# A change to a kernel

A Trainium2 kernel in raw Bass. Each change is traced through the code before it is run; then its result is given, and at the end why.

## The inputs

From the reference program:

~~~python
kernel_name = 'mk_vit_tower_d1_tok_img768_r4_f0a727'
~~~

The reference program's inputs, by name, type and shape:

~~~text
x: float32 [64, 3, 224, 224]
L0_tok_W_lin: float32 [192, 768]
L0_tok_b_lin: float32 [192]
L0_tok_cls_token: float32 [1, 192]
L0_attn_qkv_weight: float32 [576, 192]
L0_attn_proj_weight: float32 [192, 192]
L0_ffn_gate_weight: float32 [8, 192]
L0_ffn_gate_bias: float32 [8]
L0_ffn_w1: float32 [8, 128, 192]
L0_ffn_w2: float32 [8, 192, 128]
L0_ffn_w3: float32 [8, 128, 192]
L0_ffn_sw1: float32 [128, 192]
L0_ffn_sw2: float32 [192, 128]
L0_ffn_sw3: float32 [128, 192]
~~~

## The kernel

This version passes the check below. Parts that the changes do not touch are left out, as marked.

~~~python
from contextlib import ExitStack
import concourse.bass as bass
from concourse import mybir
F32 = mybir.dt.float32
F16 = mybir.dt.float16
ACT = mybir.ActivationFunctionType
ALU = mybir.AluOpType
AX = mybir.AxisListType
IMAGES = 64
CHANNELS, SIDE, GRID = 3, 224, 14
PS = SIDE // GRID
PATCHES = GRID * GRID
TOKENS = PATCHES + 1
PCHUNKS = CHANNELS * PS * PS // 128
TR = 99
SLOTS = 2 * TR
KEYS = (TR - 1, TR)
C = 192
KC = C // 2
HEADS, D = 12, 16
PAIRS = HEADS // 2
QUAD = 4
QUADS = HEADS // QUAD
# ... lines 24 to 26 left out
VB = 32
EXPERTS, INTER = 8, 128
NE = EXPERTS + 1
EGROUPS = 4
TOTAL = IMAGES * TOKENS
LANES = 4
# ... lines 33 to 38 stand in the diff
SV = 16.0
SQ = 16.0
# ... lines 41 to 43 left out
HB = 8
def reached(value):
    return not isinstance(value, int) or value > 0
def settle(eng, settled):
    eng.sem_inc(settled, 1)
class Index:
    def __init__(self, i, c, unroll=UNROLL, limit=IMAGES):
        self.i, self.c, self.unroll, self.limit = i, c, unroll, limit
    def back(self, d):
        return Index(self.i, self.c - d, self.unroll, self.limit)
    @property
    def known(self):
        return isinstance(self.i, int)
    def active(self):
        return not self.known or 0 <= self.unroll * self.i + self.c < self.limit
    def times(self, per, plus=0):
        return self.i * (self.unroll * per) + (self.c * per + plus)
    def halves(self, per, plus=0):
        return self.i * (self.unroll // 2 * per) + (self.c // 2 * per + plus)
    def quarters(self, per, plus=0):
# ... lines 64 to 70 stand in the diff
        def sb(name, shape, dt=F32):
            return ctx.enter_context(nc.sbuf_tensor(name, shape, dt))
        def sem(name):
            return ctx.enter_context(nc.semaphore(name))
        with ExitStack() as passing:
            def sa(name, shape, dt=F32):
                return passing.enter_context(nc.sbuf_tensor(name, shape, dt))
            def stage(name, shape):
                return sa(name, shape)
            def split_pair(name, shape):
                return sb(name + "_hi", shape, F16), sb(name + "_lo", shape, F16)
            lin_hi, lin_lo = split_pair("lin", [128, PCHUNKS, C])
            qkv_hi, qkv_lo = split_pair("qkv", [128, 2, 3 * C])
            proj_hi, proj_lo = split_pair("proj", [128, 2, C])
            gate_hi, gate_lo = split_pair("gate", [128, 2, EXPERTS])
# ... lines 86 to 92 stand in the diff
            eps = sb("eps", [128, 1])
            minus_half = sb("minus_half", [128, LANES])
            eps_qk = sb("eps_qk", [128, 1])
            rows = MixtureRows(nc, hidden_dram, out, sem, sb, minus_half, gate_hi, gate_lo, gbias, bef4, bef8)
            lin_f = stage("lin_f", [128, PCHUNKS, C])
            qkv_f = stage("qkv_f", [128, 2, 3 * C])
            proj_f = stage("proj_f", [128, 2, C])
            gate_f = stage("gate_f", [128, 2, EXPERTS])
            w13_f = stage("w13_f", [128, 2, NE, 2, INTER])
# ... lines 102 to 112 stand in the diff
            h_rstd = sa("h_rstd", [TR, 2])
            h_lnvar = sa("h_lnvar", [TR, 2])
            xnorm = sa("xnorm", [TR, 2, 256])
            xT_hi = sa("xT_hi", [128, 2, SLOTS], F16)
            xT_lo = sa("xT_lo", [128, 2, SLOTS], F16)
            qk_sq = sa("qk_sq", [TR, 2 * HEADS, D])
            qk_var = sa("qk_var", [TR, 2 * HEADS])
            qk_lnvar = sa("qk_lnvar", [TR, 2 * HEADS])
            qk_rstd = sa("qk_rstd", [TR, 2 * HEADS])
# ... lines 122 to 133 left out
            h2 = [sa(f"h2{p}", [TR, 2, C]) for p in range(2)]
            phase_a(nc, xp, hidden_dram, sem, rows, locals())
        phase_b(nc, out, sem, sb, rows, locals())
def phase_a(nc, xp, hidden_dram, sem, rows, bufs):
    (weights, consts_a, consts_b, lin_f, qkv_f, proj_f, w13_f, w2_f, gate_f, qk_mean, minus_half,
     w13_hi, w13_lo, w2_hi, w2_lo, gate_hi, gate_lo) = (
# ... lines 140 to 151 stand in the diff
            return ctx.enter_context(nc.psum_tensor(name, shape, dt))
        ps_hid = ps("ps_hid", [128, 512])
        ps_qk = ps("ps_qk", [128, 512])
# ... lines 155 to 161 stand in the diff
        KFIRST = HEADS * HS + KSHIFT
        flat = [x[:].rearrange("p b e -> p (b e)") for x in qk_strips]
        strips = [x[:, D:D + 2 * HEADS * HS].rearrange("p (h e) -> p h e", e=HS) for x in flat]
        high_twice = [x[:, :, 0:2 * D].rearrange("p h (two d) -> p h two d", two=2) for x in strips]
        high_once = [x[:, :, 0:D].rearrange("p (b h) d -> p b h d", b=2) for x in strips]
        low_once = [x[:, :, 0:HEADS * HS].rearrange("p b (h e) -> p b h e", e=HS)[:, :, :, 0:D] for x in qk_strips]
# ... lines 168 to 173 left out
        consts_a_loaded, consts_b_loaded = sem("consts_a_loaded"), sem("consts_b_loaded")
# ... lines 175 to 177 left out
        piece_hi_done, piece_copied, pieces_split = sem("piece_hi_done"), sem("piece_copied"), sem("pieces_split")
        v_zeroed, consts_set = sem("v_zeroed"), sem("consts_set")
# ... lines 180 to 190 stand in the diff
        qkT_out, v_set, oT_out, onThi_done = sem("qkT_out"), sem("v_set"), sem("oT_out"), sem("onThi_done")
        h_done, stats_done, mv_done = sem("h_done"), sem("stats_done"), sem("mv_done")
# ... lines 193 to 195 left out
        rden_done, onorm_done, onTlo_done, h2_done = (
            sem("rden_done"), sem("onorm_done"), sem("onTlo_done"), sem("h2_done"))
        hln_done, hrstd_done, qkln_done, qkrstd_done = (
            sem("hln_done"), sem("hrstd_done"), sem("qkln_done"), sem("qkrstd_done"))
        def b_group(g):
            return Index(0, g, 2, rows.GROUPS_B)
        ps_gate = ps_hid[:, 2 * C:512]
        def run(step):
            for k in range(IMAGES + 5):
                step(Index(0, k))
# ... lines 206 to 216 stand in the diff
                image = hidden_dram[n.times(1)]
                sp.dma_start(image[1:TOKENS].rearrange("(t p) c -> p t c", t=2),
                             h2[p][0:TR - 1, :, :]).then_inc(h2_out[p], 16)
                sp.dma_start(image[0:1], h2[p][TR - 1:TR, 1, :]).then_inc(h2_out[p], 16)
            def load_weight(n):
                tile, dram = weights[n]
                sp.dma_start(tile[:], dram).then_inc(w_loaded[n], 16)
            def step(k):
                if k.c == 2:
                    for n in (W_13, W_2, W_GATE):
# ... lines 227 to 236 stand in the diff
                    for g in range(3):
# ... lines 238 to 251 stand in the diff
        def _(pe):
            def products(outs, lhs_hi, lhs_lo, rhs_hi, rhs_lo):
                pe.matmul(outs, lhs_hi[:, 0], rhs_hi[:, 0], start=True, stop=False)
                pe.matmul(outs, lhs_hi[:, 0], rhs_lo[:, 0], start=False, stop=False)
# ... lines 256 to 280 stand in the diff
                        last = pe.transpose(feat[:, k, t * TR:(t + 1) * TR], src[:, t, k * 128:(k + 1) * 128],
                                            id32[0:TR, 0:TR])
                last.then_inc(done, 1)
            def from_xT(outs, t, cols):
                s = slice(t * TR, (t + 1) * TR)
                return products(outs, xT_hi[:, :, s], xT_lo[:, :, s], qkv_hi[:, :, cols], qkv_lo[:, :, cols])
            def qk(n, t):
# ... lines 288 to 290 left out
                    pe.wait_ge(xThi_done, n.times(1, 1))
                    pe.wait_ge(xTlo_done, n.times(1, 1))
# ... lines 293 to 304 stand in the diff
                        pe.wait_ge(id16_set, 1)
                    pe.wait_ge(qklo_done, n.times(2, t + 1))
                if reached(n.times(4, 2 * t + w)):
                    pe.wait_ge(qkT_out, n.times(4, 2 * t + w))
                for b in range(CHUNKS):
                    last = pe.transpose(qkT_ps[:, b, :], flat[t][:, w * KFIRST + b * 128:w * KFIRST + b * 128 + 128],
                                        id16[0:TR, 0:TR])
                last.then_inc(qkT_done, 1)
            def scores(n, quad):
# ... lines 314 to 316 left out
                if reached(n.times(PAIRS, 2 * quad)):
                    pe.wait_ge(exp_done, n.times(PAIRS, 2 * quad))
                for m in range(2):
                    for place in range(QUAD):
                        rows = slice(HS * (place % 2), HS * (place % 2) + HS)
                        chunk = 2 * quad + place // 2
                        last = pe.matmul(sc[:, place, m, :], kT[p][rows, chunk, m * TR:(m + 1) * TR],
                                         qT[p][rows, chunk, :], start=True, stop=True)
                last.then_inc(sc_done, 1)
# ... lines 326 to 332 stand in the diff
                for m in range(2):
                    rows = slice(0, KEYS[m])
                    for place in range(QUAD):
                        last = pe.matmul(o_quad[VB * place:VB * place + VB, :], v[p][rows, m, QUAD * quad + place, :],
                                         prob[quad][rows, place, m, :], start=(m == 0), stop=(m == 1))
                last.then_inc(av_done, 1)
            def o_by_token(n, t, before, transposed):
                if t == 0:
                    pe.wait_ge(oT_out, n.times(QUADS, QUADS))
                    if before.active():
                        pe.wait_ge(h2_done, before.times(1, 1))
# ... lines 344 to 347 left out
                for q in range(QUADS):
                    last = pe.transpose(ps_mix[0:TR, q * 128:(q + 1) * 128], oT[n.mod(2)][:, q, t * TR:(t + 1) * TR],
                                        id32[:])
                last.then_inc(otok_done, 1)
            def project(n):
# ... lines 353 to 356 left out
                for t in range(2):
                    s = slice(t * TR, (t + 1) * TR)
                    last = products(tok[:, t, :], onT_hi[:, :, s], onT_lo[:, :, s], proj_hi, proj_lo)
                last.then_inc(proj_done, 1)
            def step(k):
                n1, n2, n3, n4, n5 = (k.back(d) for d in (1, 2, 3, 4, 5))
                if n4.active():
                    attend(n4, 1)
                if n2.active():
                    if n2.c == 0:
                        pe.wait_ge(consts_a_loaded, 16 * len(consts_a))
                    pe.wait_ge(xnorm_done, n2.times(2, 2))
                    if reached(n2.times(2)):
                        pe.wait_ge(qknorm_done, n2.times(2))
                    transpose_tokens(x_feat, xnorm, xT_done)
                if n3.active():
# ... lines 373 to 388 stand in the diff
                    pe.wait_ge(onorm_done, n5.times(2, 2))
                    transpose_tokens(o_feat, o_norm, onT_done)
                if n4.active():
                    attend(n4, 2)
                if n2.active():
# ... lines 394 to 396 left out
                if n3.active():
                    scores(n3, 1)
                    attend(n3, 0)
# ... lines 400 to 419 stand in the diff
            act.preload_act_table_set("natural_log_exp_and_others")
            def attention_weights():
                act.wait_ge(w_loaded[W_LIN], 16)
                act.activation(lin_hi[:], lin_f[:], ACT.Copy, scale=SW).then_inc(lin_hi_done, 1)
                act.wait_ge(w_centred, 4)
                act.activation(qkv_hi[:], qkv_f[:], ACT.Copy, scale=SW).then_inc(qkv_hi_done, 1)
                act.wait_ge(w_loaded[W_PROJ], 16)
                act.activation(proj_hi[:], proj_f[:], ACT.Copy, scale=SW).then_inc(proj_hi_done, 1)
            def mixture_piece(i):
                if i < NE:
                    if i == 0:
                        act.wait_ge(w_loaded[W_13], 16)
                    hi, f = w13_hi[:, :, i], w13_f[:, :, i]
                elif i < NE + NE // 3:
# ... lines 434 to 436 left out
                    hi, f = w2_hi[:, three], w2_f[:, three]
                else:
                    act.wait_ge(w_loaded[W_GATE], 16)
                    hi, f = gate_hi[:], gate_f[:]
                act.activation(hi, f, ACT.Copy, scale=SW).then_inc(piece_hi_done, 1)
# ... lines 442 to 448 stand in the diff
                if reached(n.times(2, t)):
                    act.wait_ge(qkvar_done, n.times(2, t))
                act.activation(qk_sq[:], qk_ps, ACT.Square, scale=1.0 / SS).then_inc(sq_done, 1)
            def h_rstds(n):
                act.wait_ge(mv_done, n.times(2, 2))
                act.activation(h_lnvar[:], meanvar[:, :, 1], ACT.Ln, bias=eps[0:TR]).then_inc(hln_done, 1)
                act.wait_ge(hln_done, n.times(1, 1))
                act.activation(h_rstd[:], h_lnvar[:], ACT.Exp, scale=-0.5).then_inc(hrstd_done, 1)
            def qk_rstds(n, t):
                act.wait_ge(qkvar_done, n.times(2, t + 1))
                act.activation(qk_lnvar[:], qk_var[:], ACT.Ln, bias=eps_qk[0:TR],
                               scale=(SS / SQ) ** 2 / D).then_inc(qkln_done, 1)
                act.wait_ge(qkln_done, n.times(2, t + 1))
                act.activation(qk_rstd[:], qk_lnvar[:], ACT.Exp, scale=-0.5).then_inc(qkrstd_done, 1)
            def qT_copy(n, t):
                act.wait_ge(qkT_done, n.times(4, 2 * t + 1))
                if t == 0:
                    if reached(n.times(QUADS, -QUADS)):
                        act.wait_ge(sc_done, n.times(QUADS, -QUADS))
                act.activation(qT[n.mod(2)][:, :, t * TR:(t + 1) * TR], qkT_ps, ACT.Copy).then_inc(qkT_out, 1)
            def oT_copy(n, quad):
                act.wait_ge(av_done, n.times(QUADS, quad + 1))
# ... lines 471 to 473 left out
                act.activation(oT[n.mod(2)][:, quad, :], o_quad, ACT.Copy).then_inc(oT_out, 1)
# ... lines 475 to 488 left out
            def step(k):
                n1, n2, n3, n4, n5 = (k.back(d) for d in (1, 2, 3, 4, 5))
# ... lines 491 to 535 left out
        def _(dve):
# ... lines 537 to 544 left out
            def attention_weights():
                dve.wait_ge(w_loaded[W_QKV], 16)
                for k in range(2):
                    qk = qkv_f[:, k, 0:2 * C].rearrange("p (h d) -> p h d", d=D)
                    dve.tensor_reduce(qk_mean[:, k, :], qk, AX.X, ALU.add).then_inc(w_centred, 1)
                dve.wait_ge(w_centred, 2)
                dve.tensor_scalar(qk_mean[:], qk_mean[:], 1.0 / D, None, ALU.mult).then_inc(w_centred, 1)
                dve.wait_ge(w_centred, 3)
                for k in range(2):
                    qk = qkv_f[:, k, 0:2 * C].rearrange("p (h d) -> p h d", d=D)
                    mean = qk_mean[:, k, :].unsqueeze(2).broadcast_to([128, 2 * HEADS, D])
                    last = dve.tensor_tensor(qk, qk, mean, ALU.subtract)
                last.then_inc(w_centred, 1)
# ... lines 558 to 561 left out
            def mixture_piece(i):
                dve.wait_ge(piece_hi_done, i + 1)
                if i < NE:
                    hi, lo, f = w13_hi[:, :, i], w13_lo[:, :, i], w13_f[:, :, i]
                    remainder(lo[:, 0], hi[:, 0], f[:, 0])
                    dve.tensor_copy(lo[0:64, 1, 0, :], hi[0:64, 1, 0, :])
                    dve.tensor_copy(lo[64:128, 1, 1, :], hi[64:128, 1, 1, :]).then_inc(piece_copied, 1)
                    dve.wait_ge(piece_copied, i + 1)
                    remainder(hi[64:128, 1], hi[64:128, 1], f[64:128, 1]).then_inc(pieces_split, 1)
                elif i < NE + NE // 3:
                    three = slice(3 * (i - NE), 3 * (i - NE) + 3)
# ... lines 573 to 601 stand in the diff
                dve.wait_ge(stats_done, n.times(2, 2))
                settle(dve, settled)
                for t in range(2):
                    dve.bn_aggr(meanvar[:, t, :], stats[:, t, :]).then_inc(mv_done, 1)
            def norm_hidden(n, t):
                if t == 0:
                    dve.wait_ge(hrstd_done, n.times(1, 1))
                    if reached(n.times(1)):
                        dve.wait_ge(xT_done, n.times(1))
                dve.tensor_scalar(xnorm[:, t, 0:C], h[n.mod(HB)][:, t, :], meanvar[:, t, 0:1],
                                  h_rstd[:, t:t + 1], ALU.subtract, ALU.mult)
                dve.tensor_scalar(xnorm[:, t, C:256], h[n.mod(HB)][:, t, 128:C], meanvar[:, t, 0:1],
                                  h_rstd[:, t:t + 1], ALU.subtract, ALU.mult).then_inc(xnorm_done, 1)
            def xT_out(n):
                dve.wait_ge(xThi_done, n.times(1, 1))
                dve.scalar_tensor_tensor(out=xT_lo[:], in0=x_feat, scalar=SX, in1=xT_hi[:],
                                         op0=ALU.mult, op1=ALU.subtract).then_inc(xTlo_done, 1)
            def qk_variance(n, t):
                dve.wait_ge(sq_done, n.times(2, t + 1))
                dve.tensor_reduce(qk_var[:], qk_sq[:], AX.X, ALU.add).then_inc(qkvar_done, 1)
            def qk_normalise(n, t):
# ... lines 623 to 625 left out
                dve.tensor_tensor(qk_norm[t][:], qk_ps,
                                  qk_rstd[:].unsqueeze(2).broadcast_to([TR, 2 * HEADS, D]),
                                  ALU.mult).then_inc(qknorm_done, 1)
            def kT_copy(n, t):
                dve.wait_ge(qkT_done, n.times(4, 2 * t + 2))
                if t == 0:
# ... lines 632 to 644 stand in the diff
                dve.reciprocal(o_rden[:, t, :], o_tok[:, :, D]).then_inc(rden_done, 1)
                dve.wait_ge(rden_done, n.times(2, t + 1))
                if reached(n.times(1)):
                    dve.wait_ge(onT_done, n.times(1))
                for first, heads in ((0, HEADS), (C, HEADS - 8)):
                    last = dve.tensor_tensor(
# ... lines 651 to 653 left out
                last.then_inc(onorm_done, 1)
            def onT_out(n):
                dve.wait_ge(onThi_done, n.times(1, 1))
                dve.scalar_tensor_tensor(out=onT_lo[:], in0=o_feat, scalar=SX, in1=onT_hi[:],
                                         op0=ALU.mult, op1=ALU.subtract).then_inc(onTlo_done, 1)
            def residual(n):
                p = n.mod(2)
                dve.wait_ge(proj_done, n.times(1, 1))
                if reached(n.halves(32)):
                    dve.wait_ge(h2_out[p], n.halves(32))
                dve.scalar_tensor_tensor(out=h2[p][:], in0=tok, scalar=1.0 / SS, in1=h[n.mod(HB)][:],
# ... lines 665 to 688 stand in the diff
                if n5.active():
                    onT_out(n5)
                if k.c == IMAGES + 4:
                    rows.route(dve, b_group(0), 1)
                    rows.route(dve, b_group(0), 2)
                if n1.active():
                    hidden_stats(n1)
# ... lines 696 to 701 stand in the diff
                    norm_hidden(n1, 0)
# ... lines 703 to 714 stand in the diff
                    rows.stats_of(dve, b_group(0), k.c - IMAGES + 3)
                if k.c in (IMAGES + 2, IMAGES + 3):
                    if k.c == IMAGES + 2:
                        dve.wait_ge(rows.bneg_done, 1)
# ... lines 719 to 735 stand in the diff
            for t in range(2):
# ... lines 737 to 740 left out
            for p in range(2):
                last = pool.memset(v[p][:].rearrange("p t h e -> p (t h) e")[:, :, D:D + 1], 1.0)
            last.then_inc(consts_set, 1)
            def strips_of(n, t):
                pool.wait_ge(qknorm_done, n.times(2, t + 1))
                if reached(n.times(4, 2 * t - 2)):
                    pool.wait_ge(qkT_done, n.times(4, 2 * t - 2))
                pool.tensor_copy(high_twice[t], qk_norm[t][:].unsqueeze(2).broadcast_to([TR, 2 * HEADS, 2, D])).then_inc(qkhi_done, 1)
# ... lines 749 to 757 stand in the diff
                    rows.rstds(pool, b_group(0))
                if k in (IMAGES + 1, IMAGES + 2):
                    rows.rest_of(pool, b_group(0), k - IMAGES - 1)
# ... lines 761 to 763 left out
class MixtureRows:
    def __init__(self, nc, hidden_dram, out, sem, sb, minus_half, gate_hi, gate_lo, gbias, bef4, bef8):
# ... lines 766 to 794 left out
        h_in = [sem(f"h_in{p}") for p in range(3)]
# ... lines 796 to 808 left out
        GROUPS_B = FULL + 1
# ... lines 810 to 817 left out
        def load(sp, g):
            p = g.mod(3)
            if reached(g.times(2 * NE, 2 - 6 * NE)):
                sp.wait_ge(acc_done, g.times(2 * NE, 2 - 6 * NE))
            sp.dma_start(hin[p][0:rows_of(g)], part(tokens_in, g)).then_inc(h_in[p], 16)
# ... lines 823 to 858 left out
        def rstds(pool, g):
            R = rows_of(g)
# ... lines 861 to 872 left out
        def rest_of(pool, g, half_no):
            R = rows_of(g)
# ... lines 875 to 893 left out
        def gate_out(act, g, bank):
            R = rows_of(g)
# ... lines 896 to 963 left out
        self.part = part
# ... lines 965 to 969 left out
        self.load = load
# ... lines 971 to 975 left out
def phase_b(nc, out, sem, sb, rows, bufs):
    w13_hi, w13_lo, w2_hi, w2_lo, gate_hi, gate_lo, gbias, bef4, bef8, minus_half = (
        bufs[n] for n in "w13_hi w13_lo w2_hi w2_lo gate_hi gate_lo gbias bef4 bef8 minus_half".split())
    hin, y_hi, y_lo, yT_hi, yT_lo, yT_in, inner_done, acc_done, rows_of, part, tokens_out, GROUPS_B = (
        rows.hin, rows.y_hi, rows.y_lo, rows.yT_hi, rows.yT_lo, rows.yT_in, rows.inner_done, rows.acc_done, rows.rows_of, rows.part, rows.tokens_out, rows.GROUPS_B)
    with ExitStack() as ctx:
# ... lines 982 to 1095 left out
        def _(dve):
# ... lines 1097 to 1104 left out
            def accumulate(g, e):
# ... lines 1106 to 1113 left out
                for half_no in range(2):
# ... lines 1115 to 1122 left out
                    else:
                        two = acc[p][0:R, 2 * half_no:2 * half_no + 2, :].rearrange("p t c -> p (t c)")
                        last = dve.scalar_tensor_tensor(out=two, in0=ps_y[half_no][0:R, 0:2 * C],
# ... lines 1126 to 1128 left out
            def body(g):
                following, ahead = g.back(-1), g.back(-2)
# ... lines 1131 to 1169 left out
def kernel(x, L0_tok_W_lin, L0_tok_b_lin, L0_tok_cls_token, L0_attn_qkv_weight, L0_attn_proj_weight,
           L0_ffn_gate_weight, L0_ffn_gate_bias, L0_ffn_w1, L0_ffn_w2, L0_ffn_w3, L0_ffn_sw1, L0_ffn_sw2,
           L0_ffn_sw3):
    import numpy as np
# ... lines 1174 to 1192 stand in the diff
    w13 = tailed(np.stack([w1, w3], 1).reshape(NE * 2 * INTER, C)).reshape(128, 2, NE, 2, INTER)
    gate_bias = np.empty((128, LANES, EXPERTS), np.float32)
    gate_bias[:] = np.asarray(L0_ffn_gate_bias)
# ... lines 1196 to 1202 stand in the diff
        "ident": np.eye(128, dtype=np.float32), "before4": before(EGROUPS), "before8": before(EXPERTS),
# ... lines 1204 to 1206 left out
    out = nc.dram_tensor("out", (IMAGES, TOKENS, C), F32, kind="ExternalOutput").ap()
# ... lines 1208 to 1210 left out
~~~

## The check

Each version is built for the chip and then run in the instruction-level simulator with its race detector on. The run must end, and the outputs must be finite and agree with the reference within bounds. A version can fail by a data race, a semaphore race, a deadlock, NaN or inf, wrong values, a read of memory that it has not written, or a refusal by the build. The simulator fills memory that was never written with NaN and refuses most reads of bytes that still belong to an earlier tile. The race detector takes semaphore waits and drains, with what follows from them, as order. Queue order serves between TensorE's matmuls and transposes, except in the row-tile case below; on another engine it does not order a compute instruction's write after an earlier compute instruction's read, whatever the distance. It also counts as data races, when nothing orders them, two engines on one PSUM bank and 32-partition quadrant, reads included; two matmuls from different row tiles of one tiling mode into one bank and quadrant; and two Pool instructions in which different Q7 cores both read or both write the same 16 partitions, the cores being counted from each operand's start partition. A wait on an engine's compute instruction covers its earlier compute instructions. Most reads of SBUF or PSUM bytes last written under another tensor's name are refused, padding included.

## Change 1, to the kernel above

~~~diff
--- before.py
+++ after.py
@@ -33,6 +33,10 @@
 GT = 128 * LANES
 FULL = TOTAL // GT
 REST = (TOTAL - FULL * GT) // LANES
+TILES = IMAGES * PATCHES // 128
+HALF = PATCHES // 2
+AHEAD = 2
+EXTRA = 16
 SX = 64.0
 SW = 256.0
 SS = SX * SW
@@ -64,7 +68,7 @@
         return self.i * (self.unroll // 4 * per) + (self.c // 4 * per + plus)
     def mod(self, m):
         return self.c % m
-def vit_layer(nc, xp, w_lin, bias_cls, w_qkv, w_proj, w_gate, gate_bias, w13, w2,
+def vit_layer(nc, xp, w_lin, bias_in, cls_rows, w_qkv, w_proj, w_gate, gate_bias, w13, w2,
               ident, before4, before8, out):
     hidden_dram = nc.dram_tensor("hidden_dram", [IMAGES, TOKENS, C], F32).ap()
     with ExitStack() as ctx:
@@ -86,7 +90,7 @@
             w13_hi, w13_lo = split_pair("w13", [128, 2, NE, 2, INTER])
             w2_hi, w2_lo = split_pair("w2", [INTER, NE, C])
             id32 = sb("id32", [128, 128])
-            biascls = sb("biascls", [TR, 2, C])
+            bias = sb("tok_bias", [128, C])
             gbias = sb("gbias", [128, LANES, EXPERTS])
             bef4 = sb("bef4", [128, EGROUPS, EGROUPS])
             bef8 = sb("bef8", [128, EXPERTS, EXPERTS])
@@ -102,11 +106,12 @@
             w2_f = stage("w2_f", [INTER, NE, C])
             qk_mean = stage("qk_mean", [128, 2, 2 * HEADS])
             weights = [(lin_f, w_lin), (qkv_f, w_qkv), (proj_f, w_proj), (w13_f, w13), (w2_f, w2), (gate_f, w_gate)]
-            consts_a = [(id32, ident), (biascls, bias_cls)]
+            consts_a = [(id32, ident), (bias, bias_in)]
             consts_b = [(gbias, gate_bias), (bef4, before4), (bef8, before8)]
-            xin = [sa(f"xin{p}", [128, PCHUNKS, SLOTS]) for p in range(3)]
-            x_hi = [sa(f"x_hi{p}", [128, PCHUNKS, SLOTS], F16) for p in range(3)]
-            x_lo = [sa(f"x_lo{p}", [128, PCHUNKS, SLOTS], F16) for p in range(2)]
+            xin = [sa(f"xin{p}", [128, PCHUNKS, 128]) for p in range(4)]
+            x_hi = [sa(f"x_hi{p}", [128, PCHUNKS, 128], F16) for p in range(4)]
+            x_lo = [sa(f"x_lo{p}", [128, PCHUNKS, 128], F16) for p in range(2)]
+            h_rows = [sa(f"h_rows{p}", [128, C]) for p in range(4)]
             h = [sa(f"h{p}", [TR, 2, C]) for p in range(HB)]
             stats = sa("stats", [TR, 2, 6])
             meanvar = sa("meanvar", [TR, 2, 2])
@@ -140,12 +145,12 @@
         bufs[n] for n in (
             "weights consts_a consts_b lin_f qkv_f proj_f w13_f w2_f gate_f qk_mean minus_half "
             "w13_hi w13_lo w2_hi w2_lo gate_hi gate_lo").split())
-    (lin_hi, lin_lo, x_hi, x_lo, qkv_hi, qkv_lo, proj_hi, proj_lo, id32, biascls, eps, eps_qk, xin,
-     h, stats, meanvar, h_rstd, h_lnvar, xnorm, xT_hi, xT_lo, qk_sq, qk_var, qk_lnvar, qk_rstd,
+    (lin_hi, lin_lo, x_hi, x_lo, qkv_hi, qkv_lo, proj_hi, proj_lo, id32, bias, eps, eps_qk, xin,
+     h, h_rows, cls_rows, stats, meanvar, h_rstd, h_lnvar, xnorm, xT_hi, xT_lo, qk_sq, qk_var, qk_lnvar, qk_rstd,
      qk_norm, qk_strips, id16, qT, kT, v, prob, oT, o_rden, o_norm, onT_hi, onT_lo, h2) = (
         bufs[n] for n in (
-            "lin_hi lin_lo x_hi x_lo qkv_hi qkv_lo proj_hi proj_lo id32 biascls eps eps_qk xin "
-            "h stats meanvar h_rstd h_lnvar xnorm xT_hi xT_lo qk_sq qk_var qk_lnvar qk_rstd "
+            "lin_hi lin_lo x_hi x_lo qkv_hi qkv_lo proj_hi proj_lo id32 bias eps eps_qk xin "
+            "h h_rows cls_rows stats meanvar h_rstd h_lnvar xnorm xT_hi xT_lo qk_sq qk_var qk_lnvar qk_rstd "
             "qk_norm qk_strips id16 qT kT v prob oT o_rden o_norm onT_hi onT_lo h2").split())
     with ExitStack() as ctx:
         def ps(name, shape, dt=F32):
@@ -155,7 +160,8 @@
         ps_mix = ps("ps_mix", [128, 512])
         ps_o = ps("ps_o", [128, 512])
         ps_sc = ps("ps_sc", [128, QUAD, 512])
-        hid = ps_hid[0:TR, 0:2 * C].rearrange("p (t c) -> p t c", t=2)
+        hid = ps_hid[:, 0:C]
+        v_ps = ps_o[0:TR, SLOTS:SLOTS + C]
         x_feat = ps_qk[:, 0:2 * SLOTS].rearrange("p (k s) -> p k s", k=2)
         qk_ps = ps_qk[0:TR, 0:2 * C].rearrange("p (h d) -> p h d", d=D)
         qkT_ps = ps_mix[:, 0:CHUNKS * (TR + 1) // 2].bitcast(F16).rearrange("p (b s) -> p b s", s=TR + 1)[:, :, 0:TR]
@@ -180,11 +186,33 @@
         W_LIN, W_QKV, W_PROJ, W_13, W_2, W_GATE = range(6)
         PIECES = NE + NE // 3 + 1
         FIRST_PIECE = 6
-        x_in = [sem(f"x_in{p}") for p in range(3)]
-        xhi_in = [sem(f"xhi_in{p}") for p in range(3)]
+        x_in = [sem(f"x_in{p}") for p in range(4)]
+        xhi_in = [sem(f"xhi_in{p}") for p in range(4)]
+        h_in = [sem(f"h_in_a{q}") for q in range(HB)]
+        half_done = sem("half_done")
+        def halves_of(step):
+            first = AHEAD + 3 * step + step // EXTRA
+            count = 4 if step % EXTRA == EXTRA - 1 else 3
+            return [u for u in range(first, first + count) if u < 2 * TILES]
+        def slots_of(step):
+            us = halves_of(step) + [None] * 4
+            return us[0:1], us[1:2], us[2:4]
+        def pieces_of(tile):
+            found = []
+            for m in range(128 * tile // HALF, (128 * tile + 127) // HALF + 1):
+                lo, hi = max(HALF * m, 128 * tile), min(HALF * m + HALF, 128 * tile + 128)
+                found.append((m // 2, m % 2, lo - 128 * tile, lo - HALF * m, hi - lo))
+            return found
+        arrivals = [1 + n // HB for n in range(IMAGES)]
+        for j in range(TILES):
+            for n, t, row, place, rows_here in pieces_of(j):
+                for later in range(n, IMAGES, HB):
+                    arrivals[later] += 1
+        for n in range(IMAGES):
+            arrivals[n] -= n // HB
         xlo_done = sem("xlo_done")
         h2_out = rows.h2_out
-        hid_done, xT_done, qk_done, v_done = sem("hid_done"), sem("xT_done"), sem("qk_done"), sem("v_done")
+        xT_done, qk_done, v_done = sem("xT_done"), sem("qk_done"), sem("v_done")
         qkT_done, sc_done, av_done = sem("qkT_done"), sem("sc_done"), sem("av_done")
         otok_done, onT_done, proj_done = sem("otok_done"), sem("onT_done"), sem("proj_done")
         xThi_done, sq_done, exp_done = sem("xThi_done"), sem("sq_done"), sem("exp_done")
@@ -206,11 +234,20 @@
         block = ctx.enter_context(nc.Block())
         @block.sync
         def _(sp):
-            def load(n):
-                q = n.mod(3)
-                if reached(n.times(2, -4)):
-                    sp.wait_ge(xlo_done, n.times(2, -4))
-                sp.dma_start(xin[q][:], xp[n.times(1)]).then_inc(x_in[q], 16)
+            def load(j):
+                if j > 3:
+                    sp.wait_ge(xlo_done, 2 * (j - 4) + 2)
+                sp.dma_start(xin[j % 4][:], xp[j]).then_inc(x_in[j % 4], 16)
+            def place(u):
+                if u is None or u % 2 == 0:
+                    return
+                j = u // 2
+                sp.wait_ge(h_done, j + 1)
+                for n, t, row, to, rows_here in pieces_of(j):
+                    if n >= HB:
+                        sp.wait_ge(h2_done, n - HB + 1)
+                    sp.dma_start(h[n % HB][to:to + rows_here, t, :],
+                                 h_rows[j % 4][row:row + rows_here, :]).then_inc(h_in[n % HB], 16)
             def store(n):
                 p = n.mod(2)
                 sp.wait_ge(h2_done, n.times(1, 1))
@@ -227,10 +264,18 @@
                         load_weight(n)
                     for tile, dram in consts_b:
                         sp.dma_start(tile[:], dram).then_inc(consts_b_loaded, 16)
+                a, b, c = slots_of(k.c)
+                if k.c == 0:
+                    place(1)
+                else:
+                    for u in slots_of(k.c - 1)[2]:
+                        place(u)
+                for j in range(loaded(k.c - 1), loaded(k.c)):
+                    load(j)
+                place(a[0])
+                place(b[0])
                 if k.back(5).active():
                     store(k.back(5))
-                if k.back(-3).active():
-                    load(k.back(-3))
                 if k.c == IMAGES - 6:
                     for p in range(2):
                         sp.wait_ge(h2_out[p], 32 * 4)
@@ -238,14 +283,19 @@
                         rows.load(sp, b_group(g))
                 if k.c in (IMAGES + 1, IMAGES + 2):
                     rows.transposes(sp, b_group(0), k.c - IMAGES - 1)
+            def loaded(step):
+                return 4 if step < 0 else min(TILES, 6 + 3 * step // 2 + step // (2 * EXTRA))
             load_weight(W_LIN)
-            load(Index(0, 0))
+            load(0)
             load_weight(W_QKV)
             for tile, dram in consts_a:
                 sp.dma_start(tile[:], dram).then_inc(consts_a_loaded, 16)
-            load(Index(0, 1))
+            load(1)
             load_weight(W_PROJ)
-            load(Index(0, 2))
+            for q in range(HB):
+                sp.dma_start(h[q][TR - 1:TR, :, :], cls_rows).then_inc(h_in[q], 16)
+            load(2)
+            load(3)
             run(step)
             sp.wait_ge(consts_b_loaded, 16 * len(consts_b))
         @block.tensor
@@ -256,25 +306,22 @@
                 pe.matmul(outs, lhs_lo[:, 0], rhs_hi[:, 0], start=False, stop=False)
                 pe.matmul(outs, lhs_hi[:, 1], rhs_hi[:, 1], start=False, stop=False)
                 return pe.matmul(outs, lhs_lo[:, 1], rhs_lo[:, 1], start=False, stop=True)
-            def embed(n, part):
-                hi, lo = x_hi[n.mod(3)], x_lo[n.mod(2)]
-                if part == 0:
-                    pe.wait_ge(xlo_done, n.times(2, 2))
-                    if n.c == 0:
+            def embed(us):
+                for u in us:
+                    if u is None:
+                        continue
+                    j, half_no = u // 2, u % 2
+                    pe.wait_ge(xlo_done, u + 1)
+                    if u == 0:
                         pe.wait_ge(lin_split, 1)
-                    if reached(n.times(1)):
-                        pe.wait_ge(h_done, n.times(1))
-                    if reached(n.times(1, -1)):
-                        pe.wait_ge(v_set, n.times(1, -1))
-                for j in range(4 * part, 4 * part + 4):
-                    t, k = j // PCHUNKS, j % PCHUNKS
-                    s = slice(t * TR, (t + 1) * TR)
-                    pe.matmul(hid[:, t, :], hi[:, k, s], lin_hi[:, k, :], start=(k == 0), stop=False)
-                    pe.matmul(hid[:, t, :], hi[:, k, s], lin_lo[:, k, :], start=False, stop=False)
-                    last = pe.matmul(hid[:, t, :], lo[:, k, s], lin_hi[:, k, :], start=False,
-                                     stop=(k == PCHUNKS - 1))
-                if part == 2:
-                    last.then_inc(hid_done, 1)
+                    if half_no == 0 and j > 0:
+                        pe.wait_ge(h_done, j)
+                    for k in range(3 * half_no, 3 * half_no + 3):
+                        pe.matmul(hid, x_hi[j % 4][:, k, :], lin_hi[:, k, :], start=(k == 0), stop=False)
+                        pe.matmul(hid, x_hi[j % 4][:, k, :], lin_lo[:, k, :], start=False, stop=False)
+                        last = pe.matmul(hid, x_lo[j % 2][:, k, :], lin_hi[:, k, :], start=False,
+                                         stop=(k == PCHUNKS - 1))
+                    last.then_inc(half_done, 1)
             def transpose_tokens(feat, src, done):
                 for t in range(2):
                     for k in range(2):
@@ -293,12 +340,12 @@
                 if reached(n.times(2, t)):
                     pe.wait_ge(qknorm_done, n.times(2, t))
                 from_xT(ps_qk[0:TR, 0:2 * C], t, slice(0, 2 * C)).then_inc(qk_done, 1)
-            def values(n, embedded):
-                if embedded.active():
-                    pe.wait_ge(h_done, embedded.times(1, 1))
-                for t in range(2):
-                    last = from_xT(hid[:, t, :], t, slice(2 * C, 3 * C))
-                last.then_inc(v_done, 1)
+            def values(n, t, attended):
+                if t == 0 and attended.active():
+                    pe.wait_ge(oT_out, attended.times(QUADS, 1))
+                if reached(n.times(2, t)):
+                    pe.wait_ge(v_set, n.times(2, t))
+                from_xT(v_ps, t, slice(2 * C, 3 * C)).then_inc(v_done, 1)
             def transpose_qk(n, t, w):
                 if w == 0:
                     if n.c == 0 and t == 0:
@@ -326,7 +373,9 @@
             def attend(n, quad):
                 p = n.mod(2)
                 if quad == 0:
-                    pe.wait_ge(v_set, n.times(1, 1))
+                    pe.wait_ge(v_set, n.times(2, 2))
+                if quad == 1 and n.back(-1).active():
+                    pe.wait_ge(v_set, n.times(2, 4))
                 if reached(n.times(QUADS, quad)):
                     pe.wait_ge(oT_out, n.times(QUADS, quad))
                 pe.wait_ge(exp_done, n.times(PAIRS, 2 * quad + 2))
@@ -373,16 +422,15 @@
                     if n5.active():
                         pe.wait_ge(onorm_done, n5.times(2, 2))
                     transpose_qk(n3, 0, 1)
-                if n1.active():
-                    embed(n1, 1)
+                a, b, c = slots_of(k.c)
+                embed(a)
                 if n3.active():
                     transpose_qk(n3, 1, 0)
                 if n2.active():
                     qk(n2, 0)
                 if n3.active():
                     transpose_qk(n3, 1, 1)
-                if n1.active():
-                    embed(n1, 2)
+                embed(b)
                 if n3.active():
                     scores(n3, 0)
                 if n5.active():
@@ -400,20 +448,22 @@
                 if n4.active():
                     o_by_token(n4, 0, n5, n2)
                 if n2.active():
-                    values(n2, n1)
+                    values(n2, 0, n3)
                     if n4.active():
                         pe.wait_ge(onorm_done, n4.times(2, 1))
                     transpose_qk(n2, 0, 0)
                 if n3.active():
                     scores(n3, 2)
-                if k.active():
-                    embed(k, 0)
+                if n2.active():
+                    values(n2, 1, n3)
+                embed(c)
                 if n4.active():
                     o_by_token(n4, 1, n5, n2)
                 if k.c == IMAGES + 3:
-                    pe.wait_ge(v_set, IMAGES)
+                    pe.wait_ge(h_done, TILES)
                     pe.wait_ge(pieces_split, PIECES)
                     rows.gate(pe, b_group(0), ps_gate)
+            embed((0, 1))
             run(step)
         @block.scalar
         def _(act):
@@ -442,7 +492,7 @@
             def xT_out(n):
                 act.wait_ge(xT_done, n.times(1, 1))
                 if reached(n.times(1)):
-                    act.wait_ge(v_done, n.times(1))
+                    act.wait_ge(v_done, n.times(2))
                 act.activation(xT_hi[:], x_feat, ACT.Copy, scale=SX).then_inc(xThi_done, 1)
             def square(n, t):
                 act.wait_ge(qk_done, n.times(2, t + 1))
@@ -573,29 +623,34 @@
                     remainder(w2_lo[:, three], w2_hi[:, three], w2_f[:, three]).then_inc(pieces_split, 1)
                 else:
                     tailed_split(gate_hi, gate_lo, gate_f, pieces_split)
-            def split(n, half_no):
-                i = n.times(1)
+            def split(u):
+                if u >= 2 * TILES:
+                    return
+                j, half_no = u // 2, u % 2
                 if half_no == 0:
-                    dve.wait_ge(x_in[n.mod(3)], 16 * (i // 3 + 1))
-                    dve.wait_ge(xhi_in[n.mod(3)], 16 * (i // 3 + 1))
-                    if reached(n.times(1, -1)):
-                        dve.wait_ge(hid_done, n.times(1, -1))
+                    dve.wait_ge(x_in[j % 4], 16 * (j // 4 + 1))
+                    dve.wait_ge(xhi_in[j % 4], 16 * (j // 4 + 1))
+                if u > 3:
+                    dve.wait_ge(half_done, u - 3)
                 ks = slice(3 * half_no, 3 * half_no + 3)
-                dve.tensor_tensor(x_lo[n.mod(2)][:, ks, :], xin[n.mod(3)][:, ks, :], x_hi[n.mod(3)][:, ks, :],
+                dve.tensor_tensor(x_lo[j % 2][:, ks, :], xin[j % 4][:, ks, :], x_hi[j % 4][:, ks, :],
                                   ALU.subtract).then_inc(xlo_done, 1)
-            def hidden(n):
-                q = n.mod(HB)
-                if n.c == 0:
-                    dve.wait_ge(consts_a_loaded, 16 * len(consts_a))
-                    dve.wait_ge(consts_set, 1)
-                dve.wait_ge(hid_done, n.times(1, 1))
-                if reached(n.times(1, 1 - HB)):
-                    dve.wait_ge(h2_done, n.times(1, 1 - HB))
-                dve.scalar_tensor_tensor(out=h[q][:], in0=hid, scalar=1.0 / SW, in1=biascls[:],
-                                         op0=ALU.mult, op1=ALU.add).then_inc(h_done, 1)
+            def hidden(us):
+                for u in us:
+                    if u is None or u % 2 == 0:
+                        continue
+                    j = u // 2
+                    if j == 0:
+                        dve.wait_ge(consts_a_loaded, 16 * len(consts_a))
+                        dve.wait_ge(consts_set, 1)
+                    dve.wait_ge(half_done, u + 1)
+                    for n, t, row, to, rows_here in (pieces_of(j - 4) if j > 3 else ()):
+                        dve.wait_ge(h_in[n % HB], 16 * arrivals[n])
+                    dve.scalar_tensor_tensor(out=h_rows[j % 4][:], in0=hid, scalar=1.0 / SW, in1=bias[:],
+                                             op0=ALU.mult, op1=ALU.add).then_inc(h_done, 1)
             def hidden_stats(n):
                 q = n.mod(HB)
-                dve.wait_ge(h_done, n.times(1, 1))
+                dve.wait_ge(h_in[q], 16 * arrivals[n.times(1)])
                 for t in range(2):
                     dve.bn_stats(stats[:, t, :], h[q][:, t, :]).then_inc(stats_done, 1)
             def hidden_mean(n):
@@ -632,13 +687,12 @@
                     if reached(n.times(QUADS, -QUADS)):
                         dve.wait_ge(sc_done, n.times(QUADS, -QUADS))
                 dve.tensor_copy(kT[n.mod(2)][:, :, t * TR:(t + 1) * TR], qkT_ps).then_inc(qkT_out, 1)
-            def v_copy(n):
+            def v_copy(n, t):
                 p = n.mod(2)
-                dve.wait_ge(v_done, n.times(1, 1))
+                dve.wait_ge(v_done, n.times(2, t + 1))
                 if reached(n.times(QUADS, -QUADS)):
                     dve.wait_ge(av_done, n.times(QUADS, -QUADS))
-                own = v[p][:].rearrange("p t h e -> p (t h) e")[:, :, 0:D]
-                dve.tensor_scalar(own, ps_hid[0:TR, 0:2 * C].rearrange("p (h d) -> p h d", d=D), 1.0 / SS, None,
+                dve.tensor_scalar(v[p][:, t, :, 0:D], v_ps.rearrange("p (h d) -> p h d", d=D), 1.0 / SS, None,
                                   ALU.mult).then_inc(v_set, 1)
             def o_out(n, t):
                 dve.wait_ge(otok_done, n.times(2, t + 1))
@@ -665,24 +719,26 @@
                                          op0=ALU.mult, op1=ALU.add).then_inc(h2_done, 1)
             def step(k):
                 n1, n2, n3, n4, n5 = (k.back(d) for d in (1, 2, 3, 4, 5))
+                a, b, c = slots_of(k.c)
+                ahead = [u + 3 for u in halves_of(k.c)] + [2 * TILES] * 3
                 if n5.active():
                     o_out(n5, 1)
+                hidden(slots_of(k.c - 1)[2] if k.c > 0 else (1,))
                 if 0 <= k.c - FIRST_PIECE - 1 < PIECES:
                     mixture_piece(k.c - FIRST_PIECE - 1)
                 if n3.active():
                     kT_copy(n3, 0)
                 if n2.active():
                     xT_out(n2)
-                if k.active():
-                    split(k, 1)
+                split(ahead[0])
                 if n3.active():
                     kT_copy(n3, 1)
+                hidden(a)
                 if n2.active():
                     qk_variance(n2, 0)
                 if n2.active():
                     qk_normalise(n2, 0)
-                if n1.active():
-                    hidden(n1)
+                hidden(b)
                 if k.c == IMAGES + 4:
                     dve.wait_ge(consts_b_loaded, 16 * len(consts_b))
                     rows.route(dve, b_group(0), 0)
@@ -696,6 +752,7 @@
                     hidden_mean(n1)
                 if n5.active():
                     residual(n5)
+                split(ahead[1])
                 if n2.active():
                     qk_variance(n2, 1)
                 if n1.active():
@@ -703,12 +760,13 @@
                 if n4.active():
                     o_out(n4, 0)
                 if n2.active():
+                    v_copy(n2, 0)
                     qk_normalise(n2, 1)
-                    v_copy(n2)
+                    v_copy(n2, 1)
                 if n1.active():
                     norm_hidden(n1, 1)
-                if k.back(-1).active():
-                    split(k.back(-1), 0)
+                for u in ahead[2:4]:
+                    split(u)
                 if k.c == 0:
                     attention_weights()
                 if k.c in (IMAGES - 3, IMAGES - 2):
@@ -719,17 +777,18 @@
                     rows.stats_of(dve, b_group(1), k.c - IMAGES - 2)
             dve.wait_ge(lin_hi_done, 1)
             remainder(lin_lo[:], lin_hi[:], lin_f[:]).then_inc(lin_split, 1)
-            split(Index(0, 0), 0)
+            for u in range(AHEAD + 3):
+                split(u)
             run(step)
             dve.wait_ge(pieces_split, PIECES)
         @block.gpsimd
         def _(pool):
-            def load_first(n):
-                if reached(n.times(1, -2)):
-                    pool.wait_ge(hid_done, n.times(1, -2))
-                pool.dma_start(x_hi[n.mod(3)][:], xp[n.times(1)]).then_inc(xhi_in[n.mod(3)], 16)
-            for k in range(3):
-                load_first(Index(0, k))
+            def load_first(j):
+                if j > 3:
+                    pool.wait_ge(half_done, 2 * (j - 4) + 2)
+                pool.dma_start(x_hi[j % 4][:], xp[j]).then_inc(xhi_in[j % 4], 16)
+            for j in range(4):
+                load_first(j)
             pool.memset(eps[:], EPS)
             pool.memset(minus_half[:], -0.5)
             pool.memset(eps_qk[:], (SS / SQ) ** 2 * EPS)
@@ -749,9 +808,13 @@
                 pool.wait_ge(qkhi_done, n.times(2, t + 1))
                 pool.tensor_tensor(low_once[t], qk_norm[t][:].rearrange("p (b h) d -> p b h d", b=2), high_once[t],
                                   ALU.subtract).then_inc(qklo_done, 1)
+            def loaded_first(step):
+                return min(TILES, 8 + 3 * step // 2 + step // (2 * EXTRA))
+            for j in range(4, loaded_first(-1)):
+                load_first(j)
             for k in range(3, IMAGES + 3):
-                if k < IMAGES:
-                    load_first(Index(0, k))
+                for j in range(loaded_first(k - 4), loaded_first(k - 3)):
+                    load_first(j)
                 strips_of(Index(0, k - 3), 0)
                 strips_of(Index(0, k - 3), 1)
                 if k == IMAGES - 1:
@@ -1174,19 +1237,18 @@
     import concourse.bacc as bacc
     from concourse.bass_utils import run_bass_kernel_spmd
     pixels = np.asarray(x).reshape(IMAGES, CHANNELS, GRID, PS, GRID, PS).transpose(0, 1, 3, 5, 2, 4)
-    pixels = pixels.reshape(IMAGES, PCHUNKS, 128, PATCHES).transpose(0, 2, 1, 3)
-    xp = np.zeros((IMAGES, 128, PCHUNKS, SLOTS), np.float32)
-    xp[..., 0:TR] = pixels[..., 0:TR]
-    xp[..., TR:SLOTS - 1] = pixels[..., TR - 1:PATCHES]
+    pixels = pixels.reshape(IMAGES, PCHUNKS, 128, PATCHES).transpose(2, 1, 0, 3)
+    xp = np.ascontiguousarray(pixels.reshape(128, PCHUNKS, TILES, 128).transpose(2, 0, 1, 3))
     def chunked(w, rows):
         w = np.asarray(w).T
         return np.ascontiguousarray(w.reshape(w.shape[0] // rows, rows, w.shape[1]).transpose(1, 0, 2))
     def tailed(w):
         w = np.asarray(w).T
         return np.ascontiguousarray(np.stack([w[0:128], np.concatenate([w[128:C], w[128:C]])], 1))
-    bias_cls = np.empty((TR, 2, C), np.float32)
-    bias_cls[:] = np.asarray(L0_tok_b_lin)
-    bias_cls[TR - 1, 1] = np.asarray(L0_tok_cls_token)[0]
+    bias = np.empty((128, C), np.float32)
+    bias[:] = np.asarray(L0_tok_b_lin)
+    cls_rows = np.empty((1, 2, C), np.float32)
+    cls_rows[:] = np.asarray(L0_tok_cls_token)[0]
     w1 = np.concatenate([np.asarray(L0_ffn_w1), np.asarray(L0_ffn_sw1)[None]])
     w3 = np.concatenate([np.asarray(L0_ffn_w3), np.asarray(L0_ffn_sw3)[None]])
     w2 = np.concatenate([np.asarray(L0_ffn_w2), np.asarray(L0_ffn_sw2)[None]])
@@ -1196,7 +1258,7 @@
     def before(m):
         return np.ascontiguousarray(np.broadcast_to(np.tril(np.ones((m, m), np.float32), -1), (128, m, m)))
     arrays = {
-        "xp": xp, "w_lin": chunked(L0_tok_W_lin, 128), "bias_cls": bias_cls,
+        "xp": xp, "w_lin": chunked(L0_tok_W_lin, 128), "bias": bias, "cls_rows": cls_rows,
         "w_qkv": tailed(L0_attn_qkv_weight), "w_proj": tailed(L0_attn_proj_weight),
         "w_gate": tailed(L0_ffn_gate_weight), "gate_bias": gate_bias,
         "w13": np.ascontiguousarray(w13), "w2": np.ascontiguousarray(w2.transpose(2, 0, 1)),
~~~

### Trace

1. Hunks in the diff's order.
- Constants: TILES = 64*196/128 = 98, HALF = 98, AHEAD = 2, EXTRA = 16.
- Signature: `bias_in` and `cls_rows` replace `bias_cls`.
- SBUF: `biascls` becomes `bias` [128, C]. `xin` and `x_hi` become four 128-column tiles, `x_lo` two, and `h_rows` four.
- Unpack lists: `bias`, `h_rows`, `cls_rows`.
- PSUM: `hid` becomes ps_hid[:, 0:192]. `v_ps` is ps_o[0:99, 198:390].
- Semaphores and helpers: `x_in`, `xhi_in` ×4, `h_in_a` ×8, `half_done`, the half schedule and `arrivals`. `hid_done` goes.
- SP: `load(j)`, `place(u)`, class-row loads.
- PE: `embed(us)`, `values(n, t, attended)`, new `v_set` waits in `attend`, a changed step order, and a final wait on `h_done`.
- ACT: the `v_done` wait is doubled.
- DVE: `split(u)`, `hidden(us)`, stats on `h_in`, `v_copy(n, t)`, and a new step order.
- Pool: `load_first(j)` with its own schedule.
- Host: pixel layout, bias and class rows.

2. Space. The old `xin`, `x_hi`, `x_lo` and `biascls` take 14256 + 7128 + 4752 + 1536 = 27672 bytes per partition. The new set takes 12288 + 6144 + 3072 + 3072 + 768 = 25344. The total shrinks. `v_ps` ends at column 390 of 512, inside one bank.

3. Names and layout. `cls_rows` is a parameter of `vit_layer`, so `locals()` holds it. Semaphore names `h_in_a{q}` do not meet the `h_in{p}` of the rows class. The host array (98, 128, 6, 128) matches `xin[j % 4]` [128, 6, 128]. `pieces_of(0)` gives (0, 0, 0, 0, 98) and (0, 1, 98, 0, 30). `pieces_of(1)` starts at m = 1 with (0, 1, 0, 30, 68). Rows 0 to 97 of both token halves get filled, and row 98 comes from `cls_rows` once per buffer. No later piece touches row 98, so it stays valid for every reuse of `h[q]`.

4. Can `arrivals` be wrong? Its start 1 + n//8 loses n//8 at the end, leaving the class row plus all pieces of n, n-8, and so on. For n = 0 there are three DMAs: one class row and two for t = 1, plus one for t = 0, so four. The wait is 64, a full count. Pieces of n + 8 wait `h2_done >= n + 1`, which follows the reads of image n, so a later DMA cannot fill an earlier count.

5. Does ps_o hold a bank conflict between ACT's `oT_copy` and DVE's `v_copy`? `values(n2, 0, n3)` waits `oT_out >= 3*n3 + 1`, so the copy of quad 0 is over. The next write, `attend(n, 1)`, waits `v_set >= 2n + 4`, which is both value copies of image n + 1. ACT's next read needs that attend. The start flag of `values` clears bits in the bank, but by the Trainium skill's PSUM page data stays, and no accumulation group is open there on the in-order matmul queue. At the end, attend(62, 1) waits 128, and image 63 supplies it. The definition of `o_quad` is left out; 198 query columns fit below column 198.

6. `values(n, t)` reuse: t = 0 waits `v_set >= 2n`, t = 1 waits 2n + 1. `v_copy` waits `av_done >= 3n - 3`, which is attend(n-2, 2), issued earlier in the same step. ACT's `xT_out` waits `v_done >= 2n`, both products of the preceding image. Each is met by an earlier instruction.

7. Tile ring. `load(j)` waits `xlo_done >= 2(j-4)+2`, and `load_first(j)` waits `half_done` at the same figure, which covers PE and, through PE's own wait, the DVE subtract. `split(u)` waits `half_done >= u - 3`, the end of half u - 4. The initial splits are 0 to 4, then step 0 adds 5, 6, 7.

8. Trips at the start. Step 0 has halves 2, 3, 4, with slots a = 2, b = 3, c = 4. Embed(2) waits `h_done >= 1` from hidden(1), at DVE's step 0. Embed(4) waits `h_done >= 2` from hidden(3), in slot b. Step 1 has 5, 6, 7: embed(6) waits `h_done >= 3`, and hidden(5) stands in slot a. An ordinary step has one half in c, so the preceding odd half is always in an earlier slot, or in the c of the previous step.

9. What changes on a step with four halves? `halves_of(15)`: first = 2 + 45 + 0 = 47, count = 4, so 47, 48, 49, 50. `slots_of(15)` gives a = [47], b = [48], c = [49, 50]. On PE, `embed(c)` runs half 49 (tile 24, second half) and then half 50. Half 50 is j = 25, half_no = 0, and meets `if half_no == 0 and j > 0: pe.wait_ge(h_done, j)`, so it needs h_done >= 25. Tiles 0 to 23 give 24 through hidden(47). The 25th increment is hidden(49).

10. Where is hidden(49) issued? DVE's step 15 calls `hidden(a)` with 47 and `hidden(b)` with 48 only. Half 49 comes in step 16 by `hidden(slots_of(k.c - 1)[2] if k.c > 0 else (1,))`. Before it in step 16 stands `if n5.active(): o_out(n5, 1)`, with n5 = 11. That begins with `dve.wait_ge(otok_done, n.times(2, t + 1))`, here otok_done >= 24.

11. Who supplies otok_done = 24? Images 0 to 10 give 22, and `o_by_token(n4, 0, n5, n2)` at PE's step 15 (n4 = 11) gives 23. The 24th is `o_by_token(n4, 1, n5, n2)` of that step, placed after `embed(c)`. PE stands at the `h_done >= 25` wait inside embed(c), while DVE stands at `otok_done >= 24`, in front of the hidden(49) that would release PE. No other instruction increments either semaphore in the printed lines. Each queue is served in program order, so no schedule escapes.

12. Could the run stop before that? Remaining splits at step 15 are 50 to 53. The last, u = 53, waits `half_done >= 50`, which embed(49) gives, so DVE does enter step 16. SP at step 16 waits in `place(49)` for h_done >= 25 as well, which follows from the same circle.

13. Last trip for coverage: step 63 has first = 194 and keeps 194 and 195, so the schedule covers all 196 halves. The coverage is right; the order inside four-half steps is what fails.

14. Weighing. Steps 2 to 8 leave no race or illegal operand. The circle of steps 9 to 11 is certain at step 15. The forecast is a deadlock between the tensor queue at embed(50) and the vector queue at o_out(11, 1).

Verdict before the run: it deadlocks (chance of passing: 4 in 100).

### Result

The version deadlocked.

~~~text
DeadlockException: Deadlock detected!
simulate(): machine quiescent with 25 timeline(s) still parked — deadlock:
  core 0 I-13485: parked on SemWait { wait: SyncWait { sync_type: semaphore, id: 168, ant_name: Some("av_done"), wait_mode: sem_ge_imm, wait_value: Some(38), wait_reg: None }, receive_overhead_ns: 8 }
  core 0 I-17124: parked on SemWait { wait: SyncWait { sync_type: semaphore, id: 169, ant_name: Some("otok_done"), wait_mode: sem_ge_imm, wait_value: Some(24), wait_reg: None }, receive_overhead_ns: 7 }
  core 0 I-20822: parked on SemWait { wait: SyncWait { sync_type: semaphore, id: 185, ant_name: Some("qknorm_done"), wait_mode: sem_ge_imm, wait_value: Some(29), wait_reg: None }, receive_overhead_ns: 8 }
  core 0 I-263: parked on SemWait { wait: SyncWait { sync_type: semaphore, id: 179, ant_name: Some("h_done"), wait_mode: sem_ge_imm, wait_value: Some(25), wait_reg: None }, receive_overhead_ns: 0 }
  core 0 I-3458: parked on SemWait { wait: SyncWait { sync_type: semaphore, id: 179, ant_name: Some("h_done"), wait_mode: sem_ge_imm, wait_value: Some(25), wait_reg: None }, receive_overhead_ns: 29 }
[cut]
~~~

## Trying a fix

Steps 9 to 11 found it: the `h_done` 25 waits are `embed(50)`'s and `place(49)`'s, and `otok_done` 24 is `o_out(11, 1)`'s. The shown message is cut. `hidden` of the previous slot c must precede `o_out`; this also cures step 47, halves 147 and 148.

~~~diff
--- before.py
+++ after.py
@@ -722,7 +722,7 @@
                 a, b, c = slots_of(k.c)
                 ahead = [u + 3 for u in halves_of(k.c)] + [2 * TILES] * 3
+                hidden(slots_of(k.c - 1)[2] if k.c > 0 else (1,))
                 if n5.active():
                     o_out(n5, 1)
-                hidden(slots_of(k.c - 1)[2] if k.c > 0 else (1,))
                 if 0 <= k.c - FIRST_PIECE - 1 < PIECES:
                     mixture_piece(k.c - FIRST_PIECE - 1)
~~~

At step 16 `hidden(49)` needs `half_done` 50, given by `embed(49)` before the tensor queue stops, and the `h_in` counts of tile 20's images, whose pieces were placed earlier. It then gives `h_done` 25, so `embed(50)`, `o_by_token` and `o_out` follow. Buffers, counts and waits stay the same. The load schedules still reach every split in time. The main risk is a race in the new value copies, or in a left-out line, that the stop had hidden. Chance of passing: 86 in 100.

The patched version passed the check.

The pass confirms that `hidden` ahead of `o_out(n5, 1)` breaks the circle, at step 47 too. It cures the fault and keeps the whole change; the patched version was not run on a chip. Where slot c held an odd half, `o_out` now stands behind that `hidden`. Its `half_done` wait holds `o_out` up no further, since the `otok_done` that `o_out` awaits comes from work queued behind `embed(c)`. Moving `embed(c)` behind `o_by_token(n4, 1, n5, n2)` would also break this circle by the printed lines; it was not run, and part of `o_by_token` is left out. "tile 20's images" is one image, 13.

## Why change 1 failed

The deciding rule comes from the code: a wait blocks everything behind it on its engine's stream. Before the change, `embed(k, 0)` waited for `h_done` of image k - 1, which `hidden(n1)` gave in the middle of the same step, ahead of any vector wait on work queued behind that embed. A chip would hang too, since the Trainium skill's page on debugging hangs names unsatisfiable semaphore waits as a cause (chip not run).

The trace in hindsight. The forecast of a deadlock was right.

Step 4, "there are three DMAs", is false: image 0 gets four, as the same sentence then says, and the wait is 64.

Step 13, "the order inside four-half steps is what fails", is too wide. Step 31 starts at 2 + 93 + 1 = 96, so its c is 98/99, and half 98 needs only half 97 from slot b. Steps 15 and 47 have the bad order.

Step 5 rested partly on the left-out `o_quad`. The first result does not settle it, since the run stopped early. The patched version keeps those lines, and its pass supports them in the simulator.

To carry over. When a pipeline schedule sometimes adds an extra unit of work to a slot, check which parity falls there at every such step, and whether the producer of each wait inside that slot is issued before the other engine waits on work queued behind the slot.
